# A change to a kernel

A Trainium2 kernel in raw Bass. Each change is traced through the code before it is run; then its result is given, and at the end why.

## The inputs

From the reference program:

~~~python
kernel_name = 'mk_xattn_ffn_d2_seqx_r4_2155e6'
~~~

The reference program's inputs, by name, type and shape:

~~~text
x: float32 [8, 256, 256]
ctx_1024: float32 [8, 256, 256]
mask_Bx1x1xS2_ff0: float32 [8, 1, 1, 256]
L0_xattn_cq_w: float32 [256, 256]
L0_xattn_cq_b: float32 [256]
L0_xattn_ck_w: float32 [256, 256]
L0_xattn_ck_b: float32 [256]
L0_xattn_cv_w: float32 [256, 256]
L0_xattn_cv_b: float32 [256]
L0_xattn_co_w: float32 [256, 256]
L0_xattn_co_b: float32 [256]
L0_xattn_co_g: float32 [256]
L0_xattn_co_be: float32 [256]
L0_xattn_sq_w: float32 [256, 256]
L0_xattn_sq_b: float32 [256]
L0_xattn_sk_w: float32 [256, 256]
L0_xattn_sk_b: float32 [256]
L0_xattn_sv_w: float32 [256, 256]
L0_xattn_sv_b: float32 [256]
L0_xattn_so_w: float32 [256, 256]
L0_xattn_so_b: float32 [256]
L0_xattn_so_g: float32 [256]
L0_xattn_so_be: float32 [256]
L0_xattn_fi_w: float32 [256, 1024]
L0_xattn_fi_b: float32 [1024]
L0_xattn_fo_w: float32 [1024, 256]
L0_xattn_fo_b: float32 [256]
L0_xattn_fo_g: float32 [256]
L0_xattn_fo_be: float32 [256]
L0_ffn_router_w: float32 [8, 256]
L0_ffn_router_b: float32 [8]
L0_ffn_experts_inter: float32 [7, 256, 1024]
L0_ffn_experts_out: float32 [7, 1024, 256]
L1_xattn_W_q: float32 [256, 256]
L1_xattn_b_q: float32 [256]
L1_xattn_W_k: float32 [256, 256]
L1_xattn_b_k: float32 [256]
L1_xattn_W_v: float32 [256, 256]
L1_xattn_b_v: float32 [256]
L1_xattn_W_o: float32 [256, 256]
L1_xattn_b_o: float32 [256]
L1_ffn_w_router: float32 [256]
L1_ffn_W1: float32 [256, 1024]
L1_ffn_b1: float32 [1024]
L1_ffn_W2: float32 [1024, 256]
L1_ffn_b2: float32 [256]
~~~

## The kernel

This version passes the check below. Parts that the changes do not touch are left out, as marked.

~~~python
from contextlib import ExitStack
import concourse.bass as bass
import numpy as np
from concourse import mybir
F32 = mybir.dt.float32
F32R = mybir.dt.float32r
U32 = mybir.dt.uint32
ACT = mybir.ActivationFunctionType
ALU = mybir.AluOpType
AX = mybir.AxisListType
P = 128
B, S, D, H = 8, 256, 256, 16
DH = D // H
NT = B * S // P
TB = S // P
KD = D // P
HG = H // 2
F = 1024
KF = F // P
NE = 7
# ... lines 21 to 27 left out
NA = 2 * B
NSET = 3
STEP, F_STEP, E_STEP, M_STEP = 8, 6, 7, 5
T_F0 = STEP * (NA + 1) + 6.5
T_E0 = T_F0 + F_STEP * (B - 1) + 23.5
T_C0 = T_E0 + E_STEP * NE + 21
# ... lines 34 to 48 stand in the diff
        self.eng, self.sem, self.n = eng, sem, 0
    def __call__(self, ins):
# ... lines 51 to 53 left out
def side_by_side(*programs):
    waiting = [(next(p), n, p) for n, p in enumerate(programs)]
    while waiting:
        step, n, p = min(waiting, key=lambda w: w[:2])
        waiting.remove((step, n, p))
        try:
            waiting.append((next(p), n, p))
        except StopIteration:
            pass
def build(nc, x, ctxT, mask, wA, colA, rowA, fi, fo, fib, rw, rb, ein, eout, wC, colC, rowC, w1, w2, b1, out):
    moe_in = nc.dram_tensor("moe_in", [NE * CAP, D], F32, kind="Internal").ap()
    moe_out = nc.dram_tensor("moe_out", [NE * CAP + 1, D], F32, kind="Internal").ap()
    mask_dram = nc.dram_tensor("mask_dram", [B + 1, 2, HG, S], F32, kind="Internal").ap()
    x_t = x.rearrange("(t p) d -> p t d", p=P)
# ... lines 68 to 73 left out
    with scope[0] as root:
        ps = root.enter_context(nc.psum_tensor("ps", [P, 8 * 512], F32))
        S_PS, T_PS, PV_PS = ps[:, 0:1024], ps[:, 1024:2048], ps[:, 2048:2560]
        G = [ps[:, 2560 + 512 * i:3072 + 512 * i] for i in range(3)]
        xres = sb("xres", [P, NT, D])
# ... lines 79 to 85 left out
        c_hi = [sb(f"c_hi{i}", [P, KD, S], F32R) for i in range(2)]
        c_lo = [sb(f"c_lo{i}", [P, KD, S], F32R) for i in range(2)]
# ... lines 88 to 91 left out
        nmax = [sb(f"nmax{i}", [P, TB, 2, HG]) for i in range(2)]
# ... lines 93 to 99 left out
        w0_hi, w0_lo = sb("w0_hi", [P, 4, KD, D], F32R), sb("w0_lo", [P, 4, KD, D], F32R)
        rw_hi, rw_lo = sb("rw_hi", [P, KD, 8], F32R), sb("rw_lo", [P, KD, 8], F32R)
        rows = sb("rows", [P, 8, D])
        cols = sb("cols", [P, 6, KD])
# ... lines 104 to 106 left out
        zeros = sb("zeros", [P, D])
        ctx_raw = sb("ctx_raw", [P, KD, S])
# ... lines 109 to 135 left out
        kst, qst = stacks[0::2], stacks[1::2]
# ... lines 137 to 146 left out
        w0_raw = [probs[i // 2][:, i % 2] for i in range(4)]
        mrow, mhl = res[0:B, 0, :], attn[0:B].bitcast(F32R)
        W = [[(hi[:, i], lo[:, i]) for i in range(4)] for hi, lo in ((w0_hi, w0_lo), (w1_hi, w1_lo), (w0_hi, w0_lo))]
        fo_hi, fo_lo = (v[:].rearrange("p a k n -> p (a k n)").rearrange("p (k n) -> p k n", k=KF) for v in (w0_hi, w0_lo))
        sm = {k: sem(k) for k in SEMS}
# ... lines 152 to 155 left out
        def pe_project_T(pe, dst, w, src):
            for m in range(KD):
                for k in range(KD):
                    last = mm3(pe, dst[:, m * S:(m + 1) * S],
                               [v[:, k, m * P:(m + 1) * P] for v in w], [v[:, k, :] for v in src], k == 0, k == KD - 1)
            return last
# ... lines 162 to 180 left out
        ITEMS = range(3 * B)
        CROSS, SELF, SECOND = 0, 1, 2
        def layer(n):
            return n // B
        def first_of(n):
            return 0 if n < NA else NA
        def end_of(n):
# ... lines 188 to 200 stand in the diff
            return qst[1 + f % 2], kst[1 + f % 2]
        def fT(f):
            return (hT_hi, hT_lo) if f % 2 == 0 else (c_hi[0], c_lo[0])
        LT = (c_hi[1], c_lo[1])
        def ffn_start(f):
            return T_F0 + F_STEP * f
# ... lines 207 to 218 left out
        GROUPS = [(0, 4), (4, 6), (6, 7), (7, 8)]
        def group_start(g):
# ... lines 221 to 227 stand in the diff
        def e_weights(e):
            win, wout = ebuf[E_BUF[e]]
# ... lines 230 to 235 left out
        def e_out(e):
            return PV_PS if e % 2 == 0 else G[2]
        def mod_start(i):
            return T_M0 + M_STEP * i
        RT = dict(wts=0, rank=128, rmask=256, tmp=384, valid=512, slotx=640, gt=768, eq=1280, pick=1792, part=1920)
        with nc.Block() as block:
            @block.sync
            def _(sp):
# ... lines 244 to 263 stand in the diff
                    sp.dma_start(moe_out[NE * CAP:NE * CAP + 1, :], zeros[0:1, :]).then_inc(sm["zero_out"], 16)
                    yield STEP * B + 32
                    sp.wait_ge(sm["h_ready"], B)
                    sp.dma_start(rows[:, R_CO:R_CBE + 1, :], rowA[R_FO:R_FBE + 1].unsqueeze(0).to_broadcast([P, 3, D])).then_inc(sm["rowsF_ld"], 16)
                    yield T_F0 + 8
                    sp.wait_ge(sm["h_ready"], NA)
                    sp.dma_start(rows[:, R_SV:R_SBE + 1, :], rowC.unsqueeze(0).to_broadcast([P, 4, D])).then_inc(sm["rowsC_ld"], 16)
                    yield T_E0 + 2
                    sp.wait_ge(sm["fc1_ps"], KF // 2 * B)
                    sp.dma_start(m1w[:], w1.rearrange("(k p) n -> p k n", p=P)).then_inc(sm["mw_ld"], 16)
                    sp.dma_start(m2w[:], w2.rearrange("(k p) n -> p k n", p=P)).then_inc(sm["mw_ld"], 16)
                def weights():
                    for i in range(NCHUNK):
                        yield T_CHUNK[i] - (8 if i < 12 else 3)
                        if i >= 2:
                            sp.wait_ge(sm["w_lo_s"], i - 1)
                        src = chunk(i)[0]
# ... lines 281 to 287 stand in the diff
                    sp.dma_start(ctx_raw[:], ctxT[n % B].rearrange("(k p) s -> p k s", p=P)).then_inc(sm["ctx_ld"], 16)
                def stack(n, which):
                    j = n % NSET
                    dst = qst[j] if which == "q" else kst[j]
                    for s in range(2):
                        for c in range(3):
# ... lines 294 to 300 stand in the diff
                        sp.wait_ge(sm["kst_one"], n - NA + 1)
# ... lines 302 to 308 stand in the diff
                        for s in range(2):
                            sp.dma_start(kst[j][64 * s + MASK_ROW:64 * s + MASK_ROW + 2, :, :].bitcast(F32), src).then_inc(sm[f"mask_ld{j}"], 16)
                    sp.wait_ge(sm["k_split"], n + 1)
                    stack(n, "k")
                def stack_q(n):
# ... lines 314 to 316 left out
                    if n >= NA + NSET or NSET <= n < NA:
                        sp.wait_ge(sm["st_ps"], HG * (n - NSET + 1))
                    elif n >= NA:
                        sp.wait_ge(sm["kst_one"], n - NA + 1)
# ... lines 321 to 327 stand in the diff
                    for s in range(2):
# ... lines 329 to 335 stand in the diff
                        sp.wait_ge(sm["op_ps"], NA)
# ... lines 337 to 343 stand in the diff
                def expert_tokens(e):
                    yield expert_start(e) - (4 if e < 2 else 8)
                    if e == 0:
                        sp.wait_ge(sm["scat"], 16 * 2 * NT)
# ... lines 348 to 364 left out
                sp.wait_ge(sm["zero_out"], 16 * (NE * CAP // P + 1))
            @block.tensor
            def _(pe):
                def source(n):
                    return (hT_hi, hT_lo) if layer(n) == SELF else (c_hi[n % 2], c_lo[n % 2])
                def queries(n):
                    t0 = start_of(n)
                    yield t0 - 12
# ... lines 373 to 379 stand in the diff
                        pe.wait_ge(sm["k_split"], n)
                    if layer(n) == SELF:
                        pe.wait_ge(sm["h_ready"], n - B + 1)
                    else:
                        pe.wait_ge(sm["xn_ready"], n + 1 if n < B else n - B + 1)
                    pe_transpose(pe, G[0], hb(n)).then_inc(sm["hT_ps"], 1)
# ... lines 386 to 416 stand in the diff
                    pe_project(pe, G[1], W[layer(n)][2], source(n)).then_inc(sm["v_ps"], 1)
                def attention(n):
                    j, t0, last_item = n % NSET, start_of(n), end_of(n)
                    for p in range(HG):
                        yield t0 + p
                        if p == 0:
                            pe.wait_ge(sm[f"stk_k{j}"], 96 * used(n))
                            pe.wait_ge(sm[f"stk_q{j}"], 96 * used(n))
                            if n < B + NSET:
# ... lines 426 to 437 stand in the diff
                    pe.wait_ge(sm["s_max"], HG * (n + 1))
                    pe.wait_ge(sm["q_split"], min(n + 3, last_item))
                    if n >= last_item - 2:
                        if n == NA - 1:
                            pe.wait_ge(sm["fT_ready"], 1)
                        else:
                            pe.wait_ge(sm["k_split"], last_item)
# ... lines 445 to 447 left out
                    for p in range(HG):
# ... lines 449 to 451 left out
                        if n or p:
                            pe.wait_ge(sm["exp_done"], HG * n + p)
# ... lines 454 to 556 left out
                def route(g):
# ... lines 558 to 565 left out
                    for d in range(1, b - a):
                        pe.matmul(G[2][:, 8 * d:n], ones, masks[:, 0:n - 8 * d], start=False, stop=False)
                    pe.matmul(G[2][:, 0:n].rearrange("p (t e) -> p t e", e=8), ones, msum[:].unsqueeze(1).to_broadcast([P, b - a, 8]),
                              start=False, stop=True).then_inc(sm["cum_ps"], 1)
                def expert(e):
                    t0, (win, wout), xT = expert_start(e), e_weights(e), XT[e % 2]
                    hidden, dst = e_hidden(e), e_out(e)
                    yield t0 - 1.5
# ... lines 574 to 581 stand in the diff
                    for i, pair in enumerate((S_PS, T_PS)):
                        yield t0 + 1.7 * i
                        if i == 0:
                            pe.wait_ge(sm["xT_s"], e + 1)
                            pe.wait_ge(sm[f"ew_ld{E_BUF[e]}"], 32 * (E_USE[e] + 1))
# ... lines 587 to 609 left out
                def mod(i):
# ... lines 611 to 658 left out
                    pe.wait_ge(sm["ohT_s"], i + 1)
# ... lines 660 to 662 left out
                side_by_side(*(queries(n) for n in ITEMS), *(keys_values(n) for n in ITEMS), *(attention(n) for n in ITEMS),
                             *(ffn(f) for f in range(B)), *(route(g) for g in range(len(GROUPS))), *(expert(e) for e in range(NE)),
                             *(mod(i) for i in range(B)))
            @block.scalar
            def _(act):
# ... lines 668 to 687 stand in the diff
                    act.wait_ge(sm[f"{which}_ps"], n + 1)
# ... lines 689 to 695 stand in the diff
                    yield t0 - 11.6
                    act.wait_ge(sm["hT_ps"], n + 1)
                    act.activation(flat(hT_hi[:]), G[0], ACT.Copy).then_inc(sm["hT_hi_s"], 1)
                    yield from high(n, "q", t0 - 9.4)
                def attention(n):
                    t0 = start_of(n)
                    for p in range(HG):
                        yield t0 + 11.6 + p
                        act.wait_ge(sm["st_ps"], HG * n + p + 1)
                        if n == NA and p < 4:
                            act.wait_ge(sm["efc2_ps"], NE)
                        if HG * n + p >= 4:
                            act.wait_ge(sm["pv_ps"], (HG * n + p - 4) // 2 + 1)
                        act.activation(probs[p % 4][:].rearrange("p i t s -> p (i t s)"), T_PS, ACT.Exp).then_inc(sm["exp_done"], 1)
                        if p in (3, 5, 7):
                            yield from evacuate(n, (p - 3) // 2)
                    yield from evacuate(n, 3)
                    yield t0 + 24
                    act.wait_ge(sm["aT_ps"], n + 1)
                    act.activation(flat(aT_hi[:]), G[1], ACT.Copy).then_inc(sm["aT_hi_s"], 1)
# ... lines 716 to 725 left out
                def ffn(f):
# ... lines 727 to 731 left out
                    for m in range(KF):
# ... lines 733 to 741 left out
                        act.activation(g[m // 4][:, (m % 4) * S:(m % 4 + 1) * S], (S_PS, T_PS)[m // 4][:, (m % 4) * S:(m % 4 + 1) * S], ACT.Gelu,
                                       bias=fibc[:, m:m + 1]).then_inc(sm["gelu"], 1)
# ... lines 744 to 775 left out
                def mod(i):
                    t0 = mod_start(i)
                    yield t0 - 5.5
                    act.wait_ge(sm["score_s"], i + 1)
                    act.activation(sig[:, i], score[:, i], ACT.Tanh, scale=0.5).then_inc(sm["sig_t"], 1)
                    yield t0 - 2
                    act.wait_ge(sm["sel_ps"], i + 1)
                    if i:
                        act.wait_ge(sm["mfc1_ps"], 2 * i)
                    act.activation(selT[:].rearrange("p k s -> p (k s)"), S_PS[:, 0:KD * P], ACT.Copy).then_inc(sm["selT_s"], 1)
                    yield t0 + 0.7
                    act.wait_ge(sm["ohT_ps"], i + 1)
                    if i:
                        act.wait_ge(sm["upd_ps"], i)
                    act.activation(ohT[:].rearrange("p t s -> p (t s)"), S_PS[:, 512:512 + TB * P], ACT.Copy).then_inc(sm["ohT_s"], 1)
                    for m in range(KF):
                        yield t0 + 1 + 0.4 * m
                        act.wait_ge(sm["mfc1_ps"], 2 * i + m // 4 + 1)
# ... lines 794 to 800 stand in the diff
            def _(gp):
                ch = Chain(gp, sm["pchain"])
                def setup():
                    yield -100
                    gp.memset(half[:], -0.5).then_inc(sm["ident_s"], 1)
                    ch(gp.memset(ident[:], 0.0))
# ... lines 807 to 812 stand in the diff
                        if j:
                            gp.memset(qst[j][:].bitcast(F32), 1.0).then_inc(sm["init_p"], 1)
                            gp.memset(kst[j][:].bitcast(F32), 1.0).then_inc(sm["init_p"], 1)
                    yield STEP * B + 20
                    gp.wait_ge(sm["zero_out"], 16 * (NE * CAP // P + 1))
                    gp.wait_ge(sm["mask_out"], 48)
# ... lines 819 to 835 left out
                def weights():
                    for i in range(NCHUNK):
                        yield T_CHUNK[i]
                        _, hi, lo, scale = chunk(i)
                        raw = wraw[i % 2][:]
                        gp.wait_ge(sm[f"wraw_ld{i % 2}"], 16 * (i // 2 + 1))
                        if i == 8:
                            gp.wait_ge(sm["op_ps"], B)
                        if i == 12:
                            gp.wait_ge(sm["fc2_ps"], B)
                        if scale != 1.0:
                            ch(gp.tensor_scalar(raw, raw, scale, None, ALU.mult))
# ... lines 848 to 854 stand in the diff
                def context(n):
                    yield kv_start(n) - 15
                    i, count = n % 2, n if n < B else n - B
                    gp.wait_ge(sm["ctx_ld"], 16 * (count + 1))
                    if n == NA:
                        gp.wait_ge(sm["fc1_ps"], KF // 2 * B)
                    elif n == NA + 1:
                        gp.wait_ge(sm["log_ps"], B)
                    elif n >= 2:
                        gp.wait_ge(sm["v_ps"], n - 1)
                    ch(gp.tensor_copy(c_hi[i][:], ctx_raw[:]))
                    gp.tensor_tensor(c_lo[i][:], ctx_raw[:], c_hi[i][:].bitcast(F32), ALU.subtract).then_inc(sm["ctx_ready"], 1)
# ... lines 867 to 879 left out
                def add_row(dst, row):
                    return gp.tensor_tensor(dst, dst, rows[:, row, :].unsqueeze(1).to_broadcast([P, TB, D]), ALU.add)
                def attention(n):
                    a, t0 = layer(n), start_of(n)
                    if a != SELF:
                        yield t0 - 17
                        gp.wait_ge(sm["xn_var"], n + 1 if n < B else n - B + 1)
# ... lines 887 to 893 stand in the diff
                            gp.wait_ge(sm["rowsC_ld"], 16)
# ... lines 895 to 904 stand in the diff
                        normed(hb(n), xb(n), 1).then_inc(sm["h_ready"], 1)
                        gp.wait_ge(sm["h_ready"], n + 1)
                        gp.tensor_tensor(xb(n), xb(n), hb(n), ALU.add).then_inc(sm["xh_s"], 1)
                    else:
                        ch(normed(res, res, 1))
                        affine(hb(n), res[:], R_SG if a else R_CG, R_SBE if a else R_CBE).then_inc(sm["h_ready"], 1)
                def ffn(f):
                    t0 = ffn_start(f)
                    yield (STEP * (NA - 1) + 2.5) if f == 0 else t0 - 5
                    if f == 0:
                        gp.wait_ge(sm["rowsF_ld"], 16)
# ... lines 916 to 928 left out
                def scatter(g):
                    a, b = tiles_of(g)
                    for t in range(a, b):
                        yield group_start(g) + 4 + 0.6 * (t - a)
                        if t == a:
                            gp.wait_ge(sm["rt_idx"], g + 1)
                            gp.wait_ge(sm["fh_ready"], GROUPS[g][1])
                            gp.wait_ge(sm["zero_out"], 16 * (NE * CAP // P + 1))
                        for r in range(2):
# ... lines 938 to 944 stand in the diff
                    if b >= 4:
                        gp.wait_ge(sm["comb_s"], b - 3)
                    for t in range(TB):
                        for r in range(2):
                            gp.indirect_dma_start(gat[:, b % 4, t, r, :], None, moe_out, bass.IndirectOffsetOnAxis(ap=slu[:, TB * b + t, r:r + 1], axis=0),
                                                  bounds_check=NE * CAP, oob_is_err=False).then_inc(sm[f"gat_ld{b % 4}"], 16)
                def mod(i):
                    yield mod_start(i) - 7
                    gp.wait_ge(sm["score_s"], i + 1)
                    if i:
                        gp.wait_ge(sm["srow_ps"], i)
# ... lines 956 to 962 stand in the diff
            def _(dve):
# ... lines 964 to 986 stand in the diff
                    yield T_C0 + 9
                    dve.wait_ge(sm["st_y0"], 16 * 4)
                    dve.wait_ge(sm["st_y1"], 16 * 3)
                    ch(dve.memset(vext[0][:], 1.0))
# ... lines 991 to 997 left out
                    return dve.tensor_scalar(var[i][:], mv[i][:, :, 1], EPS, None, ALU.add)
# ... lines 999 to 1021 stand in the diff
                            dve.wait_ge(sm["comb_s"], n - NA + 1)
                        stats(xb(n), 0).then_inc(sm["xn_var"], 1)
                    yield t0 - 11.2
                    dve.wait_ge(sm["hT_hi_s"], n + 1)
                    low(hT_hi, hT_lo, G[0]).then_inc(sm["hT_ready"], 1)
                    yield from split(n, "q", t0 - 8.8)
                def values(n):
                    yield kv_start(n) - 4
# ... lines 1030 to 1035 stand in the diff
                    if n >= NSET:
                        dve.wait_ge(sm["pv_ps"], 4 * (n - NSET + 1))
                    else:
                        dve.wait_ge(sm["vext_s"], n + 1)
                    for t in range(TB):
                        last = dve.tensor_tensor(vext[j][:, t, :, 0:DH], G[1][:, t * D:(t + 1) * D].rearrange("p (h d) -> p h d", d=DH),
                                                 rows[:, R_SV if layer(n) else R_CV, :].rearrange("p (h d) -> p h d", d=DH), ALU.add)
                    last.then_inc(sm["v_ready"], 1)
                def attention(n):
                    j, t0 = n % NSET, start_of(n)
# ... lines 1046 to 1052 stand in the diff
                    if n:
                        dve.wait_ge(sm[f"stk_m{(n - 1) % NSET}"], 32 * used(n - 1))
                    dve.tensor_copy(m_hi[:], G[0][0:H, 0:S]).then_inc(sm["m_row"], 1)
# ... lines 1056 to 1065 left out
                    low(aT_hi, aT_lo, G[1]).then_inc(sm["aT_ready"], 1)
# ... lines 1067 to 1120 left out
                def route(g):
# ... lines 1122 to 1131 left out
                    gt, eq, pick, part = square("gt"), square("eq"), by_rank("pick"), by_rank("part")
# ... lines 1133 to 1171 left out
                def expert(e):
                    yield expert_start(e) + 7.2
                    dve.wait_ge(sm["efc2_ps"], e + 1)
# ... lines 1175 to 1177 left out
                def keep(b):
                    yield T_E0 + 2 + 5 * b
                    if b == 0:
                        dve.wait_ge(sm["fh_ready"], B)
                    for t in range(TB * b, TB * b + TB):
# ... lines 1183 to 1197 stand in the diff
                    dve.wait_ge(sm["srow_ps"], i + 1)
                    if i == 0:
                        dve.wait_ge(sm["consts_s"], 8)
                    srow = G[0][:, 0:S]
# ... lines 1202 to 1205 left out
                    if i:
                        dve.wait_ge(sm["ohT_ps"], i)
                    for t in range(TB):
                        last = dve.tensor_scalar(oh[:, t, :], slot_no, trank[:, t:t + 1], None, ALU.is_equal)
                    last.then_inc(sm["onehot"], 1)
                    dve.wait_ge(sm["sig_t"], i + 1)
# ... lines 1212 to 1214 left out
                    dve.tensor_tensor(proc[:], PV_PS[:, 0:D], rows[:, R_SV + R_B2, :], ALU.add).then_inc(sm["proc_s"], 1)
                    yield t0 + 6
                    dve.wait_ge(sm["upd_ps"], i + 1)
                    dve.wait_ge(sm["xh_s"], i + 1)
# ... lines 1219 to 1225 stand in the diff
    import numpy as _np
    import concourse.bacc as _bacc
# ... lines 1228 to 1234 left out
    def col(v):
# ... lines 1236 to 1263 left out
~~~

## The check

Each version is built for the chip and then run in the instruction-level simulator with its race detector on. The run must end, and the outputs must be finite and agree with the reference within bounds. A version can fail by a data race, a semaphore race, a deadlock, NaN or inf, wrong values, a read of memory that it has not written, or a refusal by the build. The simulator fills memory that was never written with NaN and refuses most reads of bytes that still belong to an earlier tile.

## Change 1, to the kernel above

~~~diff
--- before.py
+++ after.py
@@ -34,15 +34,15 @@
 T_M0 = T_C0 + STEP * (B - 1) + 18.5
 (R_CV, R_CO, R_CG, R_CBE, R_SV, R_SO, R_SG, R_SBE, R_FO, R_FG, R_FBE) = range(11)
 (R_LV, R_LO, R_B2, R_RT) = range(4)
-SEMS = '''x_ld0 x_ld1 w_ld0 w_ld1 w_ld2 w_ld3 wraw_ld0 wraw_ld1 w_lo_s rowsF_ld rowsC_ld small_ld mw_ld mask_in mask_out zero_out
-    ctx_ld mask_ld0 mask_ld1 mask_ld2 stk_k0 stk_k1 stk_k2 stk_q0 stk_q1 stk_q2 stk_m0 stk_m1 stk_m2
+SEMS = '''x_ld0 x_ld1 w_ld0 w_ld1 w_ld2 w_ld3 wraw_ld0 wraw_ld1 w_lo_s rowsF_ld rowsC_ld small_ld rowsA_ld mw_ld mask_in mask_out zero_out
+    ctx_ld ctx_hi_s x_ld2 mask_ld0 mask_ld1 mask_ld2 stk_k0 stk_k1 stk_k2 stk_q0 stk_q1 stk_q2 stk_m0 stk_m1 stk_m2
     ident_s zeros_s init_d init_p vext_s cols_s mask_s w0_hi w0_lo rw_done consts_s
     xn_var xn_ready h_ready ctx_ready hT_ps hT_hi_s hT_ready q_ps q_hi_s q_split k_ps k_hi_s k_split v_ps v_ready
     s_ps s_max mT_ps m_row st_ps exp_done pv_ps o_ev oT_ps o_norm aT_ps aT_hi_s aT_ready op_ps res_s ln_var resb_ready
     fT_ps fT_hi_s fT_ready fc1_ps gelu hid_hi hid_ready fc2_ps fres_s f_var f_sc f_nrm f_norm x_add f_var2 f_sc2 fh_ready
     lT_ps lT_hi_s lT_ready log_ps lg_done rt_e rt_exp rt_m cum_ps rt_idx scat
     ew_ld0 ew_ld1 ew_ld2 ew_ld3 xe_ld0 xe_ld1 xT_ps xT_s efc1_ps erelu efc2_ps y_ready st_y0 st_y1 kst_one
-    gat_ld0 gat_ld1 gat_ld2 gat_ld3 comb_s xh_s score_s spread_s srow_ps onehot sel_ps selT_s ohT_ps ohT_s sig_t
+    gat_ld0 gat_ld1 gat_ld2 gat_ld3 comb_a comb_s xh_s score_s spread_s srow_ps onehot sel_ps selT_s ohT_ps ohT_s sig_t
     mfc1_ps mgelu mfc2_ps proc_s upd_ps x_out st_out dchain pchain'''.split()
 class Chain:
     def __init__(self, eng, sem):
@@ -188,13 +188,17 @@
             return NA if n < NA else 3 * B
         def start_of(n):
             return STEP * n if n < NA else T_C0 + STEP * (n - NA)
+        def k_bank(n):
+            return G[0] if n else G[2]
+        def score_pair(n, p):
+            return T_PS if n == first_of(n) and p % 2 else S_PS
         PARTS = {"q": (q_parts[:, 0], q_parts[:, 0], q_parts[:, 1]), "k": (k_parts[:, 0], k_parts[:, 1], k_parts[:, 0])}
         def srows(n):
             return MASK_ROW if layer(n) == SECOND else SROWS
         def max_row(n):
             return MASK_ROW if layer(n) == SECOND else MAX_ROW
         def kv_start(n):
-            return T_E0 + 5 * E_STEP if n == NA else start_of(n)
+            return T_E0 + (n - NA + 5) * E_STEP if n in (NA, NA + 1) else start_of(n)
         def gbuf(f):
             return [probs[2 * (f % 2) + i][:].rearrange("p i t s -> p (i t s)") for i in range(2)]
         def hid(f):
@@ -221,7 +225,7 @@
             return ffn_start(GROUPS[g][1] - 1) + 15.5
         def tiles_of(g):
             return TB * GROUPS[g][0], TB * GROUPS[g][1]
-        E_BUF = [0, 3, 1, 2, 0, 3, 2]
+        E_BUF = [0, 3, 1, 2, 0, 3, 0]
         E_USE = [E_BUF[:e].count(E_BUF[e]) for e in range(NE)]
         def expert_start(e):
             return T_E0 + E_STEP * e
@@ -244,20 +248,25 @@
                 def setup():
                     yield -100
                     sp.dma_start(xres[:, 0:TB, :], x_t[:, 0:TB, :]).then_inc(sm["x_ld0"], 16)
-                    for i in (0, 1):
+                    yield -98
+                    for i in (1, 0):
                         sp.dma_start(w0_raw[i], wA[i].rearrange("(k p) n -> p k n", p=P)).then_inc(sm[f"w_ld{i}"], 16)
                     sp.dma_start(cols[:, 0:4, :], colA).then_inc(sm["cols_s"], 16)
+                    sp.dma_start(xres[:, TB:2 * TB, :], x_t[:, TB:2 * TB, :]).then_inc(sm["x_ld1"], 16)
+                    sp.dma_start(w0_raw[2], wA[2].rearrange("(k p) n -> p k n", p=P)).then_inc(sm["w_ld2"], 16)
+                    sp.dma_start(rows[:, 0:2, :], rowA[0:2].unsqueeze(0).to_broadcast([P, 2, D])).then_inc(sm["rowsA_ld"], 16)
+                    sp.dma_start(w0_raw[3], wA[3].rearrange("(k p) n -> p k n", p=P)).then_inc(sm["w_ld3"], 16)
                     sp.dma_start(cols[:, 4:6, :], colC).then_inc(sm["cols_s"], 16)
-                    yield -90
-                    sp.dma_start(xres[:, TB:NT, :], x_t[:, TB:NT, :]).then_inc(sm["x_ld1"], 16)
-                    for i in (2, 3):
-                        sp.dma_start(w0_raw[i], wA[i].rearrange("(k p) n -> p k n", p=P)).then_inc(sm[f"w_ld{i}"], 16)
-                    sp.dma_start(rows[:], rowA[0:8].unsqueeze(0).to_broadcast([P, 8, D])).then_inc(sm["small_ld"], 16)
+                    yield -12
+                    sp.dma_start(xres[:, 2 * TB:4 * TB, :], x_t[:, 2 * TB:4 * TB, :]).then_inc(sm["x_ld2"], 16)
+                    yield 2
+                    sp.dma_start(rows[:, 2:8, :], rowA[2:8].unsqueeze(0).to_broadcast([P, 6, D])).then_inc(sm["small_ld"], 16)
+                    sp.dma_start(xres[:, 4 * TB:NT, :], x_t[:, 4 * TB:NT, :]).then_inc(sm["x_ld2"], 16)
                     sp.dma_start(fibc[:], fib).then_inc(sm["small_ld"], 16)
                     sp.dma_start(rbr[:], rb.to_broadcast([P, 8])).then_inc(sm["small_ld"], 16)
                     sp.dma_start(rw_raw[:], rw.rearrange("(k p) n -> p k n", p=P)).then_inc(sm["small_ld"], 16)
                     sp.dma_start(b1c[:], b1).then_inc(sm["small_ld"], 16)
-                    yield 14
+                    yield 44
                     sp.wait_ge(sm["zeros_s"], 1)
                     for i in range(NE * CAP // P):
                         sp.dma_start(moe_in[i * P:(i + 1) * P, :], zeros[:]).then_inc(sm["zero_out"], 16)
@@ -281,7 +290,7 @@
                         dst = wraw[i % 2][:] if 4 <= i < 8 else wraw[i % 2][:].rearrange("p (a n) -> p a n", a=KD)
                         sp.dma_start(dst, src).then_inc(sm[f"wraw_ld{i % 2}"], 16)
                 def context(n):
-                    yield kv_start(n) - 20
+                    yield kv_start(n) - 20 if n else -99
                     done = n if n < B else n - B
                     if done:
                         sp.wait_ge(sm["ctx_ready"], done)
@@ -294,7 +303,7 @@
                             sp.dma_start(dst[64 * s + DH * c:64 * s + DH * (c + 1), :, :].bitcast(F32), PARTS[which][c][:, s, :].bitcast(F32)).then_inc(sm[f"stk_{which}{j}"], 16)
                 def stack_k(n):
                     j = n % NSET
-                    yield kv_start(n) - 5
+                    yield kv_start(n) - 5 if n else -9
                     if n >= NA + NSET or NSET <= n < NA:
                         sp.wait_ge(sm["st_ps"], HG * (n - NSET + 1))
                     elif n >= NA:
@@ -302,7 +311,7 @@
                     elif n:
                         sp.wait_ge(sm["init_p"], 2 * n)
                     else:
-                        sp.wait_ge(sm["init_d"], 1)
+                        sp.wait_ge(sm["init_d"], 2)
                     if n < B + NSET:
                         sp.wait_ge(sm["mask_out"], 48)
                         src = mask_dram[n] if n < B else mask_dram[B]
@@ -321,7 +330,7 @@
                     elif n:
                         sp.wait_ge(sm["init_p"], 2 * n)
                     else:
-                        sp.wait_ge(sm["init_d"], 1)
+                        sp.wait_ge(sm["init_d"], 2)
                     stack(n, "q")
                     yield t0 + 9.3
                     sp.wait_ge(sm["m_row"], n + 1)
@@ -329,7 +338,7 @@
                         r = 64 * s + max_row(n)
                         sp.dma_start(qst[j][r:r + 1, :, :].bitcast(F32), m_hi[HG * s:HG * (s + 1), :].bitcast(F32)).then_inc(sm[f"stk_m{j}"], 16)
                 def expert_weights(e):
-                    yield (T_F0 + 2, T_F0 + 10, ffn_start(6) + 6, ffn_start(7) + 6, *(expert_start(k) + 7.5 for k in (0, 1, 3)))[e]
+                    yield (T_F0 + 2, T_F0 + 10, ffn_start(6) + 6, ffn_start(7) + 6, *(expert_start(k) + 7.5 for k in (0, 1, 4)))[e]
                     if e == 0:
                         sp.wait_ge(sm["st_ps"], HG * NA)
                     elif e == 1:
@@ -337,7 +346,7 @@
                     elif e < 4:
                         sp.wait_ge(sm["fc2_ps"], e + 5)
                     else:
-                        sp.wait_ge(sm["efc2_ps"], (0, 1, 3)[e - 4] + 1)
+                        sp.wait_ge(sm["efc2_ps"], (0, 1, 4)[e - 4] + 1)
                     win, wout = e_weights(e)
                     sp.dma_start(win, ein[e * D:(e + 1) * D, :].rearrange("(k p) n -> p k n", p=P)).then_inc(sm[f"ew_ld{E_BUF[e]}"], 16)
                     sp.dma_start(wout, eout[e * F:(e + 1) * F, :].rearrange("(k p) n -> p k n", p=P)).then_inc(sm[f"ew_ld{E_BUF[e]}"], 16)
@@ -373,7 +382,7 @@
                     if n == 0:
                         pe.wait_ge(sm["ident_s"], 2)
                     if n == NA:
-                        pe.wait_ge(sm["k_split"], n + 1)
+                        pe.wait_ge(sm["k_split"], n + 2)
                     elif n == NA + 1:
                         pe.wait_ge(sm["q_split"], n)
                     elif n:
@@ -386,31 +395,33 @@
                     yield t0 - 10
                     pe.wait_ge(sm["hT_ready"], n + 1)
                     if n == 0:
-                        pe.wait_ge(sm["w0_lo"], 1)
+                        pe.wait_ge(sm["w0_lo"], 2)
                     elif n == B:
                         pe.wait_ge(sm["w_lo_s"], 4)
                     pe_project_T(pe, G[0], W[layer(n)][0], (hT_hi, hT_lo)).then_inc(sm["q_ps"], 1)
                 def keys_values(n):
                     t0, r = kv_start(n), n - first_of(n)
-                    yield t0 - 7
+                    yield t0 - 7 if n else -15
                     if r >= 2:
                         pe.wait_ge(sm["m_row"], n - 1)
-                    elif n != NA:
+                    elif n == NA + 1:
+                        pe.wait_ge(sm["k_split"], n)
+                    elif n and n != NA:
                         pe.wait_ge(sm["q_split"], n + 1)
                     if layer(n) != SELF:
                         pe.wait_ge(sm["ctx_ready"], n + 1 if n < B else n - B + 1)
                     if n == 0:
-                        pe.wait_ge(sm["w0_lo"], 2)
+                        pe.wait_ge(sm["w0_lo"], 1)
                     elif n == NA:
                         pe.wait_ge(sm["w_lo_s"], NCHUNK)
-                    pe_project_T(pe, G[0], W[layer(n)][1], source(n)).then_inc(sm["k_ps"], 1)
+                    pe_project_T(pe, k_bank(n), W[layer(n)][1], source(n)).then_inc(sm["k_ps"], 1)
                     yield t0 - 4.7
                     if n == 0:
                         pe.wait_ge(sm["w0_lo"], 3)
                     elif n == NA:
                         pe.wait_ge(sm["xT_s"], 5)
                     elif n == NA + 1:
-                        pe.wait_ge(sm["xT_s"], NE)
+                        pe.wait_ge(sm["xT_s"], NE - 1)
                         pe.wait_ge(sm["v_ready"], n)
                     elif r <= 3:
                         pe.wait_ge(sm["v_ready"], n)
@@ -426,12 +437,14 @@
                                 pe.wait_ge(sm[f"mask_ld{j}"], 32 * used(n))
                         if n == NA and p == 0:
                             pe.wait_ge(sm["erelu"], 2 * NE)
-                        elif n or p:
+                        elif n != first_of(n) or p == HG:
                             pe.wait_ge(sm["s_max"], HG * n + p)
+                        elif p >= 2:
+                            pe.wait_ge(sm["s_max"], HG * n + p - 1)
                         for t in range(TB):
                             for s in range(2):
                                 a, b = 64 * s, 64 * s + srows(n)
-                                last = pe.matmul(S_PS[:, 512 * s + S * t:512 * s + S * (t + 1)], qst[j][a:b, p, t * P:(t + 1) * P],
+                                last = pe.matmul(score_pair(n, p)[:, 512 * s + S * t:512 * s + S * (t + 1)], qst[j][a:b, p, t * P:(t + 1) * P],
                                                  kst[j][a:b, p, :], start=True, stop=True)
                         last.then_inc(sm["s_ps"], 1)
                     yield t0 + 8.1
@@ -574,8 +587,8 @@
                     pe.wait_ge(sm[f"xe_ld{e % 2}"], 16 * (e // 2 + 1))
                     if e == 0:
                         pe.wait_ge(sm["lT_ready"], B)
-                    elif e == 5:
-                        pe.wait_ge(sm["v_ready"], NA + 1)
+                    elif e >= 5:
+                        pe.wait_ge(sm["v_ready"], NA + e - 4)
                     else:
                         pe.wait_ge(sm["xT_s"], e)
                     pe_transpose(pe, G[1], XE[e % 2]).then_inc(sm["xT_ps"], 1)
@@ -668,20 +681,24 @@
                 def setup():
                     yield -100
                     act.dma_start(mrow, mask).then_inc(sm["mask_in"], 16)
-                    for i, at in enumerate((-95, -95, -60, -30)):
+                    yield -96
+                    act.wait_ge(sm["ctx_ld"], 16)
+                    act.activation(c_hi[0][:], ctx_raw[:], ACT.Copy).then_inc(sm["ctx_hi_s"], 1)
+                    for i, at in ((1, -95), (0, -94), (2, -60), (3, -30)):
                         yield at
                         act.wait_ge(sm[f"w_ld{i}"], 16)
                         act.activation(w0_hi[:, i], w0_raw[i], ACT.Copy, scale=QSCALE if i == 0 else 1.0).then_inc(sm["w0_hi"], 1)
-                        if i == 0:
-                            act.wait_ge(sm["mask_s"], 1)
-                            for c in range(2):
-                                act.dma_start(mask_dram[0:B, c], mhl[:, c, :].bitcast(F32).unsqueeze(1).to_broadcast([B, HG, S])).then_inc(sm["mask_out"], 16)
-                            act.wait_ge(sm["zeros_s"], 1)
-                            act.dma_start(mask_dram[B], zeros[0:2, :].unsqueeze(1).to_broadcast([2, HG, S])).then_inc(sm["mask_out"], 16)
+                def mask_rows():
+                    yield -59
+                    act.wait_ge(sm["mask_s"], 1)
+                    for c in range(2):
+                        act.dma_start(mask_dram[0:B, c], mhl[:, c, :].bitcast(F32).unsqueeze(1).to_broadcast([B, HG, S])).then_inc(sm["mask_out"], 16)
+                    act.wait_ge(sm["zeros_s"], 1)
+                    act.dma_start(mask_dram[B], zeros[0:2, :].unsqueeze(1).to_broadcast([2, HG, S])).then_inc(sm["mask_out"], 16)
                 def high(n, which, at):
-                    part, col = (q_parts, 2 * layer(n)) if which == "q" else (k_parts, 2 * layer(n) + 1)
+                    part, col, bank = (q_parts, 2 * layer(n), G[0]) if which == "q" else (k_parts, 2 * layer(n) + 1, k_bank(n))
                     yield at
-                    if n == 0 and which == "q":
+                    if n == 0 and which == "k":
                         act.wait_ge(sm["cols_s"], 35)
                     if n == NA and which == "k":
                         act.wait_ge(sm["rt_idx"], len(GROUPS))
@@ -689,7 +706,7 @@
                     if n:
                         act.wait_ge(sm[f"stk_{which}{(n - 1) % NSET}"], 96 * used(n - 1))
                     for m in range(KD):
-                        last = act.activation(part[:, 0, m, :], G[0][:, m * S:(m + 1) * S], ACT.Identity, bias=cols[:, col, m:m + 1])
+                        last = act.activation(part[:, 0, m, :], bank[:, m * S:(m + 1) * S], ACT.Identity, bias=cols[:, col, m:m + 1])
                     last.then_inc(sm[f"{which}_hi_s"], 1)
                 def queries(n):
                     t0 = start_of(n)
@@ -794,7 +811,7 @@
                         if i >= 2 and m == 0:
                             act.wait_ge(sm["mfc2_ps"], i - 1)
                         act.activation(mg[:, i % 2, m, :], T_PS[:, m * P:(m + 1) * P], ACT.Gelu_apprx_tanh, bias=b1c[:, m:m + 1]).then_inc(sm["mgelu"], 1)
-                side_by_side(setup(), *(queries(n) for n in ITEMS), *(high(n, "k", kv_start(n) - 6.4) for n in ITEMS), *(attention(n) for n in ITEMS),
+                side_by_side(setup(), mask_rows(), *(queries(n) for n in ITEMS), *(high(n, "k", kv_start(n) - 6.4 if n else -14.5) for n in ITEMS), *(attention(n) for n in ITEMS),
                              *(ffn(f) for f in range(B)), *(route(g) for g in range(len(GROUPS))), *(expert(e) for e in range(NE)),
                              *(mod(i) for i in range(B)))
             @block.gpsimd
@@ -807,6 +824,7 @@
                     gp.affine_select(out=ident[:], in_=ident[:], compare_op=ALU.not_equal, fill=1.0, base=0,
                                      pattern=[[-1, P]], channel_multiplier=1).then_inc(sm["ident_s"], 1)
                     gp.memset(zeros[:], 0.0).then_inc(sm["zeros_s"], 1)
+                    gp.memset(qst[0][:].bitcast(F32), 1.0).then_inc(sm["init_d"], 1)
                     for j in range(NSET):
                         yield -14 + 8 * j
                         gp.memset(vext[j][:], 1.0).then_inc(sm["vext_s"], 1)
@@ -848,7 +866,7 @@
                         ch(gp.tensor_copy(hi, raw))
                         gp.tensor_tensor(lo, raw, hi.bitcast(F32), ALU.subtract).then_inc(sm["w_lo_s"], 1)
                 def router_weights():
-                    yield 5
+                    yield 20
                     gp.wait_ge(sm["small_ld"], 80)
                     ch(gp.tensor_copy(rw_hi[:], rw_raw[:]))
                     gp.tensor_tensor(rw_lo[:], rw_raw[:], rw_hi[:].bitcast(F32), ALU.subtract).then_inc(sm["rw_done"], 1)
@@ -887,7 +905,7 @@
                         power(0)
                         last = normed(hb(n), xb(n), 0)
                         last.then_inc(sm["xn_ready"], 1)
-                    yield t0 - 11
+                    yield t0 - 3
                     if a == SECOND:
                         gp.wait_ge(sm["xn_ready"], n - B + 1)
                         if n == NA:
@@ -895,10 +913,14 @@
                         add_row(xb(n), R_SV + R_LO).then_inc(sm["resb_ready"], 1)
                     else:
                         if n == 0:
+                            gp.wait_ge(sm["rowsA_ld"], 16)
+                        elif n == B:
                             gp.wait_ge(sm["small_ld"], 80)
                         gp.wait_ge(sm["hT_ps"], n + 1)
                         add_row(hb(n), R_SO if a else R_CO).then_inc(sm["resb_ready"], 1)
                     yield t0 + 29
+                    if n == 0:
+                        gp.wait_ge(sm["small_ld"], 80)
                     gp.wait_ge(sm["ln_var"], n + 1)
                     power(1)
                     if a == SECOND:
@@ -938,7 +960,7 @@
                             gp.indirect_dma_start(moe_in, bass.IndirectOffsetOnAxis(ap=slu[:, t, r:r + 1], axis=0), hres[:, t, :], None,
                                                   bounds_check=NE * CAP - 1, oob_is_err=False).then_inc(sm["scat"], 16)
                 def gather(b):
-                    yield T_E0 + E_STEP * NE + 2 + 3 * b
+                    yield T_E0 + E_STEP * NE + 2 + 0.5 * b if b < 2 else start_of(NA + b - 2) - 16.9
                     if b == 0:
                         gp.wait_ge(sm["st_y0"], 16 * 4)
                         gp.wait_ge(sm["st_y1"], 16 * 3)
@@ -956,7 +978,7 @@
                     else:
                         gp.wait_ge(sm["comb_s"], B)
                     gp.tensor_copy(spread[:], score[:, i].unsqueeze(2).to_broadcast([P, TB, P])).then_inc(sm["spread_s"], 1)
-                side_by_side(setup(), weights(), router_weights(), *(context(n) for n in ITEMS if layer(n) != SELF), *(attention(n) for n in ITEMS),
+                side_by_side(setup(), weights(), router_weights(), *(context(n) for n in ITEMS if n and layer(n) != SELF), *(attention(n) for n in ITEMS),
                              *(ffn(f) for f in range(B)), *(scatter(g) for g in range(len(GROUPS))), *(gather(b) for b in range(B)),
                              *(mod(i) for i in range(B)))
             @block.vector
@@ -964,23 +986,27 @@
                 ch = Chain(dve, sm["dchain"])
                 def setup():
                     yield -100
-                    for stack in (kst[0], qst[0]):
-                        last = dve.memset(stack[:].bitcast(F32), 1.0)
-                    last.then_inc(sm["init_d"], 1)
+                    dve.memset(kst[0][:].bitcast(F32), 1.0).then_inc(sm["init_d"], 1)
+                    yield -96
+                    dve.wait_ge(sm["ctx_hi_s"], 1)
+                    dve.tensor_tensor(c_lo[0][:], ctx_raw[:], c_hi[0][:].bitcast(F32), ALU.subtract).then_inc(sm["ctx_ready"], 1)
+                    yield -93
                     dve.wait_ge(sm["cols_s"], 32)
                     for i in (0, 2, 4):
                         dve.tensor_scalar(cols[:, i, :], cols[:, i, :], QSCALE, None, ALU.mult).then_inc(sm["cols_s"], 1)
-                    yield -98
+                    yield -92
                     dve.wait_ge(sm["mask_in"], 16)
                     ch(dve.tensor_scalar(mrow, mrow, -3.0e38, None, ALU.max))
                     ch(dve.tensor_copy(mhl[:, 0, :], mrow))
                     dve.tensor_tensor(mhl[:, 1, :], mrow, mhl[:, 0, :].bitcast(F32), ALU.subtract).then_inc(sm["mask_s"], 1)
-                    for i, at in enumerate((-94, -94, -60, -30)):
+                def first_weights():
+                    for count, (i, at) in enumerate(((1, -95), (0, -94), (2, -60), (3, -30))):
                         yield at
-                        dve.wait_ge(sm["w0_hi"], i + 1)
+                        dve.wait_ge(sm["w0_hi"], count + 1)
                         dve.scalar_tensor_tensor(w0_lo[:, i], w0_raw[i], QSCALE if i == 0 else 1.0, w0_hi[:, i].bitcast(F32),
                                                  ALU.mult, ALU.subtract).then_inc(sm["w0_lo"], 1)
-                    for count, (e, j) in enumerate(((2, 1), (4, 0), (6, 2))):
+                def second_stacks():
+                    for e, j in ((2, 1), (3, 2), (6, 0)):
                         yield expert_start(e) + 8
                         dve.wait_ge(sm["efc2_ps"], e + 1)
                         dve.memset(kst[j][:].bitcast(F32), 1.0).then_inc(sm["kst_one"], 1)
@@ -999,23 +1025,23 @@
                 def low(dst_hi, dst_lo, bank):
                     return dve.tensor_tensor(flat(dst_lo[:]), bank, flat(dst_hi[:]).bitcast(F32), ALU.subtract)
                 def split(n, which, at):
-                    part, col = (q_parts, 2 * layer(n)) if which == "q" else (k_parts, 2 * layer(n) + 1)
+                    part, col, bank = (q_parts, 2 * layer(n), G[0]) if which == "q" else (k_parts, 2 * layer(n) + 1, k_bank(n))
                     yield at
-                    if n == 0 and which == "q":
+                    if n == 0 and which == "k":
                         dve.wait_ge(sm["cols_s"], 35)
                     dve.wait_ge(sm[f"{which}_hi_s"], n + 1)
                     for m in range(KD):
-                        last = dve.scalar_tensor_tensor(part[:, 1, m, :], G[0][:, m * S:(m + 1) * S], cols[:, col, m:m + 1],
+                        last = dve.scalar_tensor_tensor(part[:, 1, m, :], bank[:, m * S:(m + 1) * S], cols[:, col, m:m + 1],
                                                         part[:, 0, m, :].bitcast(F32), ALU.add, ALU.subtract)
                     last.then_inc(sm[f"{which}_split"], 1)
                 def queries(n):
                     t0 = start_of(n)
                     if layer(n) != SELF:
-                        yield t0 - 18
-                        if n == 0:
-                            dve.wait_ge(sm["x_ld0"], 16)
-                        if n == 1:
-                            dve.wait_ge(sm["x_ld1"], 16)
+                        yield (-97, -25)[n] if n < 2 else t0 - 18
+                        if n < 2:
+                            dve.wait_ge(sm[f"x_ld{n}"], 16)
+                        elif n in (2, 4):
+                            dve.wait_ge(sm["x_ld2"], 8 * n)
                         if n:
                             dve.wait_ge(sm["xn_ready"], n if n < B else n - B)
                         if layer(n) == SECOND:
@@ -1030,6 +1056,8 @@
                     j = n % NSET
                     dve.wait_ge(sm["v_ps"], n + 1)
                     if n == 0:
+                        dve.wait_ge(sm["rowsA_ld"], 16)
+                    if n == B:
                         dve.wait_ge(sm["small_ld"], 80)
                     if n == NA:
                         dve.wait_ge(sm["rowsC_ld"], 16)
@@ -1046,7 +1074,7 @@
                     for p in range(HG):
                         yield t0 + 0.5 + p
                         dve.wait_ge(sm["s_ps"], HG * n + p + 1)
-                        dve.tensor_reduce(nmax[n % 2][:, :, :, p].rearrange("p t s -> p s t"), S_PS.rearrange("p (s t k) -> p s t k", s=2, t=TB),
+                        dve.tensor_reduce(nmax[n % 2][:, :, :, p].rearrange("p t s -> p s t"), score_pair(n, p).rearrange("p (s t k) -> p s t k", s=2, t=TB),
                                           AX.X, ALU.max, negate=True).then_inc(sm["s_max"], 1)
                     yield t0 + 8.9
                     dve.wait_ge(sm["mT_ps"], n + 1)
@@ -1183,15 +1211,16 @@
                         last = dve.scalar_tensor_tensor(xres[:, t, :], hres[:, t, :], noop[:, t:t + 1], xres[:, t, :], ALU.mult, ALU.add)
                     ch(last)
                 def combine(b):
-                    yield start_of(NA + b) - 18.5
+                    yield start_of(NA + b) - 20.4
                     dve.wait_ge(sm[f"gat_ld{b % 4}"], 64 * (b // 4 + 1))
                     for r in range(2):
+                        if r:
+                            yield start_of(NA + b) - 19.4
+                            dve.wait_ge(sm["comb_a"], b + 1)
                         for t in range(TB):
                             tile = TB * b + t
                             last = dve.scalar_tensor_tensor(xres[:, tile, :], gat[:, b % 4, t, r, :], wsel[:, tile, r:r + 1], xres[:, tile, :], ALU.mult, ALU.add)
-                        if r == 0:
-                            ch(last)
-                    last.then_inc(sm["comb_s"], 1)
+                        last.then_inc(sm["comb_a" if r == 0 else "comb_s"], 1)
                 def mod(i):
                     t0 = mod_start(i)
                     yield t0 - 5
@@ -1219,7 +1248,7 @@
                     for t in range(TB):
                         last = dve.scalar_tensor_tensor(xb(i)[:, t, :], PV_PS[:, t * D:(t + 1) * D], sig[:, i, t:t + 1], xb(i)[:, t, :], ALU.mult, ALU.add)
                     last.then_inc(sm["x_out"], 1)
-                side_by_side(setup(), *(queries(n) for n in ITEMS), *(split(n, "k", kv_start(n) - 5.8) for n in ITEMS), *(values(n) for n in ITEMS),
+                side_by_side(setup(), first_weights(), second_stacks(), *(queries(n) for n in ITEMS), *(split(n, "k", kv_start(n) - 5.8 if n else -14.3) for n in ITEMS), *(values(n) for n in ITEMS),
                              *(attention(n) for n in ITEMS), *(ffn(f) for f in range(B)), *(route(g) for g in range(len(GROUPS))),
                              *(expert(e) for e in range(NE)), *(keep(b) for b in range(B)), *(combine(b) for b in range(B)), *(mod(i) for i in range(B)))
 def kernel(**inputs):
~~~

### Trace

1. The hunks in order.
   - SEMS: adds rowsA_ld, ctx_hi_s, x_ld2, comb_a.
   - Helpers: `k_bank(n)` puts item 0's keys in G[2]; `score_pair` alternates S_PS and T_PS for items 0 and NA; kv_start changes for NA+1.
   - E_BUF: the last entry becomes 0.
   - SP setup: new load order, x split over x_ld0/x_ld1/x_ld2, rows split over rowsA_ld and small_ld, zero fill at 44.
   - SP context(0) at -99, stack_k(0) at -9, init_d raised to 2, expert weights 6 after expert 4.
   - PE queries: k_split n+2 at NA; w0_lo 2 for q.
   - PE keys_values: item 0 at -15 with no q_split wait; w0_lo 1; xT_s NE-1.
   - PE scores: s_max waits and banks. PE expert: v_ready for e >= 5.
   - ACT setup: c_hi[0], weight order 1,0,2,3, mask_rows at -59; `high` takes a bank; k(0) at -14.5.
   - Pool: qst[0] memset, router at 20, residual add at t0-3, rowsA/small_ld waits, gather times, context(0) dropped.
   - DVE: c_lo[0], first_weights, second_stacks, split bank, x_ld waits, rowsA wait, score_pair, comb_a, lists.

2. init_d: DVE memsets kst[0] with one increment, Pool memsets qst[0] with the other. Both stack_k(0) and stack_q(0) wait for 2, which needs both. Closed.

3. Counts of split loads. small_ld receives rows 2:8, fibc, rbr, rw_raw, b1c: 5 x 16 = 80, the waited value. rowsA_ld covers rows 0 and 1, R_CV and R_CO, which values(0) and the Pool add of item 0 read. R_CG and R_CBE (2, 3) are read at t0+29, after the new small_ld wait. R_SV is read at n == B, where the wait stands on DVE and Pool. Closed.

4. x_ld2: two loads of 16, with waits of 16 at n=2 and 32 at n=4. Can the second load feed the wait for 16? The DMA page of the Trainium skill warns that two DMAs in flight on one semaphore can meet the first wait early. The DVE wait sits at step 16-18 = -2. The second load is issued at step 2. SP's stack_q(1) waits for q_split 2, which DVE raises at 8-8.8 = -0.8, after its x_ld2 wait. If stack_q(1) is placed before step 2, the load is ordered. Its yield is in lines 314-316, left out, so nothing rests on this.

5. Startup of the weights. ACT order is 1, 0, 2, 3; DVE waits w0_hi count+1 in the same order. k(0) waits w0_lo 1 (index 1), q(0) waits 2 (index 0 too), v(0) waits 3 (index 2). Context: SP loads at -99, ACT makes c_hi[0] and raises ctx_hi_s, DVE makes c_lo[0] and raises ctx_ready to 1, PE waits 1. No cycle shows. mask_rows follows mask_s, raised by DVE at -92 on loads that SP issues without waits. Closed.

6. The order on PE around item 0, by yields:
   - -15: k(0) into G[2], after ctx_ready 1 and w0_lo 1.
   - -12: hT(0) into G[0].
   - -10: q(0) into G[0], raising q_ps.
   - -4.7: v(0) into G[1], after w0_lo 3.
   - -4 (8-12): queries(1), `pe_transpose(pe, G[0], hb(n))`.
   - 0: attention(0), which waits stk_q0.

   The readers of q(0) in G[0] are ACT at -9.4 (`high`) and DVE at -8.8 (`split`, raising q_split to 1).

7. Is the transpose of item 1 into G[0] held until q(0) has been read? Its waits for n=1 are `pe.wait_ge(sm["k_split"], n)`, value 1, and xn_ready 2. Before the change k(0) itself waited q_split 1 and also lay in G[0], so k_split 1 implied that q(0) was read. Now keys_values(0) skips the wait, since `elif n and n != NA` is false at n=0, and DVE issues split k(0) at -14.3, ahead of split q(0) at -8.8. So k_split 1 is raised before q(0) is even projected. It no longer covers the reader.

8. Can xn_ready 2 cover it? Pool raises it in attention(1) at 8-17 = -9, after xn_var 2. DVE raises xn_var 2 in queries(1), now at -25, waiting x_ld1 and xn_ready 1. Step -25 precedes -8.8 in the DVE stream. The printed Pool work before -9 (setup at -14, attention(0) at -17) waits on nothing after q_split 1. No edge arises there.

9. Other PE waits between q(0) and step -4: v(0) waits only w0_lo 3, raised at -60. keys_values(1) waits q_split 2 but stands at 8-7 = 1. attention(0)'s stk_q0 wait, which does imply q_split 1, stands at 0. Both come after the transpose. All wait lines of queries(1) before its transpose are printed. Hence PE's write of G[0] for item 1 and the reads of q(0) by ACT and DVE are unordered. It is the same bank and the same partitions. The PSUM page of the Trainium skill states that TensorE writing while ScalarE or VectorE reads one bank and quadrant collides, with no arbitration. This is a missing edge on every schedule.

10. For comparison, item 2: hT(2) at step 4 waits k_split 2, and k(1) at step 1 waited q_split 2 in G[0]. Only item 0 is open. At n=NA, k_split NA+2 covers both early key reads; k(NA+1) waits k_split NA+1. Closed.

11. Scores of item 0: p=0 in S_PS, p=1 in T_PS, p=2 waits s_max 1, p=7 waits s_max 6, which covers p=5 in T_PS. At NA, `erelu` 2*NE precedes both banks. Closed.

12. Expert buffers: E_BUF = 0,3,1,2,0,3,0. Buffer 2 ends with expert 3, buffer 1 with expert 2, buffer 0 with expert 6. second_stacks clears kst 1, 2, 0 after experts 2, 3, 6, and NA+1 uses slot 2 with kst_one 2. The weights of expert 6 wait efc2_ps 5, after expert 4 is done with buffer 0. G[1] for expert 6 waits v_ready NA+2. Closed.

13. combine: the second half waits comb_a b+1 on the same engine, after the first half's increment. Closed.

14. Weighing: the G[0] hazard of steps 7 to 9 stands at the start of the run and follows from printed lines alone; the x_ld2 question depends on a left-out yield and probably closes. The overwrite need not happen in time for a happens-before detector to report it. The forecast is a data race on PSUM bank G[0] between item 1's transpose and the reads of item 0's queries.

Verdict before the run: it fails with a data race (chance of passing: 10 in 100).

### Result

The version failed with a data race.

~~~text
PsumBankConflict: PSUM bank conflict (core 0): Activation READ(ps) and the earlier PE WRITE(ps) both use PSUM bank 5, partitions 0-31, and nothing orders them: the earlier instruction is PE instruction #44 and engine Activation is only synchronized with PE instructions through #28.
Prior Instruction I-762 :  PE Matmult out=[dt.float32@ps_set+2944:[[4096, 128], [1, 128]]] in=[dt.float32@ident_set:[[128, 128], [1, 128]], dt.float32@hres_set+896:[[4096, 128], [1, 128]]] start_tensor_calc=True stop_tensor_calc=True is_transpose=True tile_size=(128, 128) tile_position=(0, 0)  update:S[hT_ps]++1
Current Instruction I-7378 : ACT Activation wait:S[q_ps]>=1 out=[dt.float32r@q_parts_set:[[1024, 128], [1, 256]]] in=[dt.float32@ps_set+2560:[[4096, 128], [1, 256]], dt.float32@cols_set:[[12, 128], [1, 1]], 1, 0] func=ActivationFunctionType.Identity 
~~~

## Trying a fix

Step 7 found it. PE #44 transposes `hres_set+896`, item 1's tile 3, into bank 5, `G[0]` (2560/512). Activation I-7378, holding only `q_ps>=1` and ordered through #28, still reads item 0's queries there. Item 1's transpose needs `q_split` 1; item NA+1 already waits likewise.

~~~diff
--- before.py
+++ after.py
@@ -384,5 +384,5 @@
                     if n == NA:
                         pe.wait_ge(sm["k_split"], n + 2)
-                    elif n == NA + 1:
+                    elif n in (1, NA + 1):
                         pe.wait_ge(sm["q_split"], n)
                     elif n:
~~~

DVE raises `q_split` 1 after `q_hi_s` 1, so both readers of item 0's queries finish before the transpose. `split` of keys 0 stands earlier on DVE, so `k_split` 1 stays covered. The producers stand at -9.4 and -8.8 against the wait at -4 and need nothing later from PE, so no deadlock arises. The main risk is a hidden second fault in left-out lines, such as `x_ld2`, the bank of early keys or the changed expert buffers. Chance of passing: 70 in 100.

The patched version passed the check.

The pass confirms that waiting for `q_split` 1 orders item 1's transpose after both reads, and that no further fault showed in the check; the patched version was not run on a chip. The patch cures the fault. Of the change it gives up only the freedom to overwrite `G[0]` before the queries are read. The same wait could stand directly before `pe_transpose(pe, G[0], hb(n))`.

## Why change 1 failed

The PSUM page of the Trainium skill decides the case: two engines that access one bank and quadrant need an order, and the chip does not arbitrate. An overlap raises an error and corrupts reads, and an early overwrite loses item 0's queries, so a chip is exposed too. Before the change, the wait of keys_values(0) on `q_split` 1, in front of a write to the same bank, gave `k_split` that meaning.

The trace in hindsight. The forecast of a data race was right. Steps 7 to 9 decided it and hold.

Step 5 is false in a detail. It puts `mask_s` "on loads that SP issues without waits", but the `mask_in` load is `act.dma_start(mrow, mask)`, issued by Activation. The step's conclusion stands.

Step 4 rested on the yield of stack_q(1) and on its wait for `q_split` 2, and neither line is printed. The patched version keeps both `x_ld2` loads and their waits, so the check accepts them as they stand. Its pass also covers the areas that steps 10 to 13 closed. Neither settles anything about a chip.

To carry over. When a projection moves to another PSUM bank and drops its wait, list the later waits that relied on it to imply that the old bank had been read, and check that the next writer of that bank is still ordered after those reads, by a wait of its own or by one that implies them.
